# A change to a kernel

A Trainium2 kernel in raw Bass. Each change is traced through the code before it is run; then its result is given, and at the end why.

## The inputs

From the reference program:

~~~python
kernel_name = 'mk_gnn_resnorm_d4_gnn_r64_21f854'
~~~

The reference program's inputs, by name, type and shape:

~~~text
x: float32 [100000, 64]
src: int32 [50000]
dst: int32 [50000]
edge_attr_16: float32 [50000, 16]
edge_type_32: int32 [50000]
edge_weight: float32 [50000]
edge_weight_n2: float32 [50000]
L0_gnn_Wq: float32 [4, 16, 16]
L0_gnn_Wk: float32 [4, 16, 16]
L0_gnn_Wv: float32 [4, 16, 16]
L1_gnn_l1_wq: float32 [64, 128]
L1_gnn_l1_bq: float32 [128]
L1_gnn_l1_wk: float32 [64, 128]
L1_gnn_l1_bk: float32 [128]
L1_gnn_l1_wv: float32 [64, 128]
L1_gnn_l1_bv: float32 [128]
L1_gnn_l1_ws: float32 [64, 64]
L1_gnn_l1_bs: float32 [64]
L1_gnn_l2_wq: float32 [64, 128]
L1_gnn_l2_bq: float32 [128]
L1_gnn_l2_wk: float32 [64, 128]
L1_gnn_l2_bk: float32 [128]
L1_gnn_l2_wv: float32 [64, 128]
L1_gnn_l2_bv: float32 [128]
L1_gnn_l2_ws: float32 [64, 64]
L1_gnn_l2_bs: float32 [64]
L2_gnn_basis: float32 [30, 64, 64]
L2_gnn_coeff: float32 [32, 30]
L2_gnn_self_weight: float32 [64, 64]
L2_gnn_bias: float32 [64]
L3_gnn_W_msg: float32 [2, 144, 128]
L3_gnn_b_msg: float32 [2, 128]
L3_gnn_W_ih: float32 [2, 192, 128]
L3_gnn_W_hh: float32 [2, 192, 64]
L3_gnn_b_ih: float32 [2, 192]
L3_gnn_b_hh: float32 [2, 192]
~~~

## The kernel

This version passes the check below. Parts that the changes do not touch are left out, as marked.

~~~python
from contextlib import ExitStack
import concourse.bass as bass
from concourse import mybir
F32 = mybir.dt.float32
I32 = mybir.dt.int32
ALU = mybir.AluOpType
ACT = mybir.ActivationFunctionType
AX = mybir.AxisListType.X
P = 128
SLOTS = 4
GROUP = P * SLOTS
ROWS = 8
CHUNK = P * ROWS
CROWS = 4
CCHUNK = P * CROWS
BIG = 1e30
NOWHERE = 1 << 20
EPS = 1e-5
# ... lines 19 to 24 stand in the diff
RANK_CHUNK = 896
ZCOLS = 3584
def wait(eng, sem, value):
# ... lines 28 to 51 stand in the diff
    def __call__(self, ins):
        self.n += 1
        ins.then_inc(self.sem, 1)
        self.eng.wait_ge(self.sem, self.n)
def gnn_kernel(nc, x, src, dst, attr, etype, ew, ew2, Wq0, Wk0, Wv0, wq, bq, wk, bk, wv, bv, ws, bs,
               basis, coeff, self_w, rel_bias, Wmsg, bmsg, Wih, Whh, bih, bhh, out):
    N, D = x.shape
    E = src.shape[0]
    NA = attr.shape[1]
    H0, FH = Wq0.shape[0], Wq0.shape[1]
    H1 = wq[0].shape[1] // D
    NREL, NB = coeff.shape
    NPAIR = NREL // 2
# ... lines 65 to 67 left out
    EP = NG * GROUP
    EC = EP // P
    NCH = -(-N // CHUNK)
    NCH += NCH % 2
    NP = NCH * CHUNK
    NCC = NP // CCHUNK
    AW = D + 32
    EW = D + NA + 1
    PARTS, REST = E // EC, E % EC
    LAST_PARTS = (N - (NCH - 1) * CHUNK) // ROWS
# ... lines 78 to 84 stand in the diff
        prep_only = ExitStack()
        def sb(name, shape, dt=F32, life=ctx):
            return life.enter_context(nc.sbuf_tensor(name, shape, dt))
        def sem(name):
            return ctx.enter_context(nc.semaphore(name))
        def pair(name, shape, dt=F32, n=2):
            return [sb(f"{name}{k}", shape, dt) for k in range(n)]
        def sems(name, n=2):
            return [sem(f"{name}{k}") for k in range(n)]
# ... lines 94 to 98 left out
        aggw = dram("aggw", (NP, AW))
        meta_d, attr_d = dram("meta_d", (EP, META)), dram("attr_d", (EP, NA))
        srec_d, satt_d, key_d = dram("srec_d", (EP, META)), dram("satt_d", (EP, NA)), dram("key_d", (EP,))
        srcf_d, type_d, same_d = (dram(n, (EP,)) for n in ("srcf_d", "type_d", "same_d"))
        tgt_d = dram("tgt_d", (EP + 2,))
        logit_d, coef_d = dram("logit_d", (H1, EP)), dram("coef_d", (H1, EP))
        xst_d = dram("xst_d", (NG, D, GROUP))
        relw_d = dram("relw_d", (NREL, D * D))
# ... lines 107 to 112 stand in the diff
        qkv_w = sb("qkv_w", [D, 3 * D])
        wk_t, wq_t = pair("wk_t", [P, P]), pair("wq_t", [P, P])
        wv_t = pair("wv_t", [D, P])
# ... lines 116 to 121 stand in the diff
        rel_id = sb("rel_id", [P, NPAIR])
        gate_w = pair("gate_w", [P, GI])
# ... lines 124 to 130 stand in the diff
        flag, flag_i = sb("flag", [P, 1]), sb("flag_i", [1, 1], I32)
        sc_a, sc_b, sc_c = (sb(n, [P, H1, EC]) for n in ("sc_a", "sc_b", "sc_c"))
        end_col, in_col = sb("end_col", [P, H1]), sb("in_col", [P, H1])
        end_row, in_row = sb("end_row", [H1, P]), sb("in_row", [H1, P + 1])
        def once(name, shape, dt=F32):
            return sb(name, shape, dt, prep_only)
# ... lines 137 to 159 left out
        sameb = epair("sameb", [P, GROUP])
# ... lines 161 to 163 left out
        prod = epair("prod", [P, GROUP])
# ... lines 165 to 167 left out
        eq = epair("eq", [P, SLOTS, GROUP])
        junk = esb("junk", [P, SLOTS, GROUP])
        cnt, gap, shift = epair("cnt", [P, SLOTS]), epair("gap", [P, SLOTS]), epair("shift", [P, SLOTS])
        q_t, qk_t, msg_t = epair("q_t", [P, SLOTS, D]), epair("qk_t", [P, SLOTS, D]), epair("msg_t", [P, SLOTS, D])
# ... lines 172 to 181 stand in the diff
        ps = ctx.enter_context(nc.psum_tensor("ps", [P, 8, 512], F32))
        phase_done = sem("phase_done")
        ends_of = {}
        def phase_end(eng, name):
            n = ends_of.setdefault(name, len(ends_of) + 1)
            eng.drain().then_inc(phase_done, 1)
            eng.wait_ge(phase_done, 5 * n)
        def steady(eng):
            eng.wait_ge(const_ready, 1)
        def spread(flat, parts):
            return flat.unsqueeze(0).broadcast_to([parts, flat.shape[0]])
        def group_of(flat, i, k):
            return flat[bass.ds((UNROLL * i + k) * GROUP, GROUP)]
# ... lines 195 to 198 left out
        def slot_of(t, j):
            return t.rearrange("f (p j) -> f j p", j=SLOTS)[:, j, :]
        const_ready, in_ready, w_ready, dve_step = (sem(n) for n in ("const_ready", "in_ready", "w_ready", "dve_step"))
        raw_ready, pe_turned, act_moved, rel_stored = (
            sem(n) for n in ("raw_ready", "pe_turned", "act_moved", "rel_stored"))
        w_late = sem("w_late")
        agg0_zero, tables_zero = sem("agg0_zero"), sem("tables_zero")
        flag_sum, flag_set = sem("flag_sum"), sem("flag_set")
        sort_key, sort_in, sort_counted, sort_staged, sort_put, sort_back = (
            sem(n) for n in ("sort_key", "sort_in", "sort_counted", "sort_staged", "sort_put", "sort_back"))
        tgt_stored, tgt_in, recs_stored = sem("tgt_stored"), sem("tgt_in"), sem("recs_stored")
        end_ready, end_turned = sem("end_ready"), sem("end_turned")
        said = {}
        def consts(pool):
            g = nc.gpsimd
            n = [0]
            def const(ins):
                n[0] += 1
# ... lines 217 to 224 stand in the diff
            const(g.memset(stops[0:1, 0:1], -1.0))
            const(g.memset(stops[0:1, 1:2], -2.0))
            said["blank"] = n[0]
            const(g.affine_select(out=ident[:], in_=ident[:], compare_op=ALU.not_equal, fill=1.0, base=0,
                                  pattern=[[-1, P]], channel_multiplier=1))
            const(g.affine_select(out=later[:], in_=later[:], compare_op=ALU.is_gt, fill=0.0, base=0,
                                  pattern=[[-1, SLOTS], [1, GROUP]], channel_multiplier=-SLOTS))
            const(g.memset(head_sum[0:D, 0:1], float(D) ** -0.5))
            const(g.memset(head_sum[D:P, 1:2], float(D) ** -0.5))
            const(g.iota(trash[:], pattern=[[1, SLOTS]], base=NP, channel_multiplier=SLOTS,
                         allow_small_or_imprecise_dtypes=True))
            const(g.iota(rel_id[0:D, :], pattern=[[2, NPAIR]], base=0, channel_multiplier=0,
                         allow_small_or_imprecise_dtypes=True))
            const(g.iota(rel_id[D:P, :], pattern=[[2, NPAIR]], base=1, channel_multiplier=0,
# ... lines 239 to 246 stand in the diff
            sp.wait_ge(const_ready, said["blank"])
            for t, flat, at in ((dst_i, dst, 0), (src_i, src, 0), (type_i, etype, 0), (w1_t, ew, 0),
                                (w2_t, ew2, 0), (next_i, dst, 1)):
                sp.dma_start(t[0:PARTS, :], flat[at:at + PARTS * EC].rearrange("(p c) -> p c", c=EC)) \
                  .then_inc(in_ready, 16)
                sp.dma_start(t[PARTS:PARTS + 1, 0:REST - at], flat[at + PARTS * EC:E].unsqueeze(0)) \
# ... lines 253 to 255 left out
            sp.dma_start(att[PARTS:PARTS + 1, 0:REST, :], attr[PARTS * EC:E, :].unsqueeze(0)).then_inc(in_ready, 16)
            n = [0]
            def put(to, of):
                n[0] += 1
                with nc.allow_non_contiguous_dma(reason="small weights"):
                    sp.dma_start(to, of).then_inc(w_ready, 16)
# ... lines 262 to 328 left out
        def prep_scalar(act):
# ... lines 330 to 337 left out
            for r in range(2):
# ... lines 339 to 343 left out
                a.copy(whhT[r][:], ps[0:D, 2, 0:GI]).then_inc(act_moved, 1)
                act.wait_ge(pe_turned, 2 * r + 2)
                a.copy(gate_w[r][:], ps[:, 3, 0:GI])
                a.copy(gate_v[r][0:NA + 1, 0:GI], ps[0:NA + 1, 4, 0:GI]).then_inc(act_moved, 1)
            act.wait_ge(pe_turned, 5)
            a.copy(coeffT[:], ps[0:NB, 5, 0:NREL]).then_inc(act_moved, 1)
            for c in range(NBC):
                act.wait_ge(pe_turned, 6 + c)
                a.copy(relw_t[:, 512 * c:512 * (c + 1)], ps[0:NREL, 6 + c % 2, :]).then_inc(act_moved, 1)
        rec_i = rec[:].bitcast(I32)
# ... lines 354 to 361 stand in the diff
            st(v.tensor_copy(rec[:, :, M_DSTF], dst_i[:]))
            st(v.tensor_copy(rec[:, :, M_TYPE], type_i[:]))
            st(v.tensor_copy(rec_i[:, :, M_SRC], src_i[:]))
# ... lines 365 to 372 left out
        def unsorted(eng):
            eng.wait_ge(flag_set, 1)
# ... lines 375 to 493 left out
        def order_tensor(pe):
            pe.wait_ge(dve_step, said["ends"])
            for kind in range(4):
                mm = nc.tensor.transpose(ps[0:H1, 0, kind * P:(kind + 1) * P], ends2[:, kind, :], ident[:])
            mm.then_inc(ends_turned, 1)
            seg_scan_tensor(pe, 0, True)
        def order_sync(sp):
# ... lines 501 to 511 left out
            sp.wait_ge(dve_step, said["records"])
            sp.dma_start(flat(same_d), psame[:]).then_inc(recs_stored, 16)
            sp.dma_start(meta_d.rearrange("(p c) k -> p c k", c=EC), rec[:]).then_inc(recs_stored, 16)
# ... lines 515 to 521 stand in the diff
            uses += [(f"e1{r}", NG, dict(loaded=1, gathered=2 * SLOTS, kept=1, extra=1)),
                     (f"e2{r}", NG, dict(loaded=3 + H1, scattered=SLOTS)),
                     (f"n{1 + r}", NCH, dict(loaded=2 + r, stored=1))]
# ... lines 525 to 543 stand in the diff
        def record(k, m):
            return lambda j: meta[k][:, j, m:m + 1].bitcast(I32)
        def rows_of(k):
            return lambda j: idx[k][:, j:j + 1]
        def gather(pool, to, table, column, done):
            steady(pool)
            for j in range(SLOTS):
                nc.gpsimd.indirect_dma_start(
                    to[:, j, 0:D] if to.shape[2] != D else to[:, j, :], None, table,
                    bass.IndirectOffsetOnAxis(ap=column(j), axis=0)).then_inc(done, 16)
        def evac(out_, in_):
            return nc.scalar.copy(out_, in_)
        e0_turned, e0_copied, e0_qkv, e0_q, e0_qk, e0_al, e0_aw, e0_msg, e0_eq, e0_cnt, e0_shift, e0_idx, e0_sum, \
            e0_out = (sem(f"e0_{n}") for n in ("turned", "copied", "qkv", "q", "qk", "al", "aw", "msg", "eq", "cnt",
# ... lines 558 to 560 left out
        def e0_sync(sp):
            def load(i, k):
# ... lines 563 to 566 left out
                sp.dma_start(meta[k][:], group_rec(i, k)).then_inc(loaded[k], 16)
                sp.dma_start(rowb[k][:], spread(group_of(srcf_d, i, k), P)).then_inc(loaded[k], 16)
# ... lines 569 to 571 left out
        def e0_gpsimd(pool):
            pool.wait_ge(agg0_zero, 16 * (NP * D // (P * ZCOLS) + 1))
            def take(i, k):
                pool.wait_ge(loaded[k], landed("loaded", "e0", i, k))
                wait(pool, e0_turned, nth(0, i - 1, k))
                gather(pool, rows[k], x[:, :], record(k, M_DST), gathered[k])
# ... lines 578 to 584 stand in the diff
                        agg0[:, :], bass.IndirectOffsetOnAxis(ap=idx[k][:, j:j + 1], axis=0),
                        outd[k][:, j, :], None, compute_op=ALU.add).then_inc(scattered[k], 16)
            pipeline(pool, NG, take, (3, give))
            wait_all(pool, "scattered", "e0")
        def e0_tensor(pe):
            t = nc.tensor
            def front(i, k):
                pe.wait_ge(gathered[k], landed("gathered", "e0", i, k))
                wait(pe, e0_copied, nth(0, i, k) - 2)
                steady(pe)
                for j in range(SLOTS):
                    mm = t.transpose(ps[0:D, k % 2, j * P:(j + 1) * P], rows[k][:, j, 0:D], ident[:])
                mm.then_inc(e0_turned, 1)
            def middle(i, k):
# ... lines 599 to 602 left out
                for j in range(SLOTS):
                    mm = t.matmul(qkv_ps[k % 2][:, j, 0:3 * D], turn[k][0:D, j * P:(j + 1) * P], qkv_w[:],
                                  start=True, stop=True)
                mm.then_inc(e0_qkv, 1)
            def back(i, k):
# ... lines 608 to 611 left out
                for j in range(SLOTS):
                    for m in range(SLOTS):
                        mm = t.matmul(ps[:, 6 + k % 2, j * D:(j + 1) * D], slot_of(eq[k][:, m, :], j),
# ... lines 615 to 617 left out
        def e0_scalar(act):
            def front(i, k):
# ... lines 620 to 626 left out
            def back(i, k):
# ... lines 628 to 670 left out
            sem(f"e1_{n}") for n in ("turned", "copied", "qk", "k", "prod", "sum", "logit"))
        def e1_sync(sp, r):
            def load(i, k):
# ... lines 674 to 684 left out
        def e1_tensor(pe, r):
            t = nc.tensor
            def front(i, k):
# ... lines 688 to 690 left out
                for j in range(SLOTS):
                    mm = t.transpose(ps[:, k % 2, j * P:(j + 1) * P], rows[k][:, j, :], ident[:])
# ... lines 693 to 698 left out
            def back(i, k):
# ... lines 700 to 703 left out
        def e1_scalar(act, r):
            def front(i, k):
# ... lines 706 to 718 left out
            def back(i, k):
# ... lines 720 to 775 left out
        def e2_sync(sp, r):
            def load(i, k):
# ... lines 778 to 789 left out
        def e2_tensor(pe, r):
            t = nc.tensor
            def front(i, k):
# ... lines 793 to 795 left out
            def back(i, k):
# ... lines 797 to 799 left out
                for j in range(SLOTS):
                    mm = t.matmul(ps[:, 2 + k % 2, j * D:(j + 1) * D], slot_of(scan[k][:], j), head_mean[:],
# ... lines 802 to 804 left out
        def run_scan(dve, i, k, rows_, of, done, r):
            dve.wait_ge(done, nth(r, i, k) - 1) if not (isinstance(i, int) and nth(r, i, k) == 1) else None
            nc.vector.tensor_tensor_scan(scan[k][0:rows_, :], sameb[k][0:rows_, :], of,
                                         scan[k - 1][0:rows_, GROUP - 1:GROUP], ALU.mult, ALU.add) \
              .then_inc(done, 1)
# ... lines 810 to 820 left out
        def e2_scalar(act, r):
            def back(i, k):
# ... lines 823 to 827 left out
        def e2_gpsimd(pool, r):
# ... lines 829 to 833 left out
            wait_all(pool, "scattered", f"e2{r}")
        e3_twice, e3_turned, e3_copied, e3_masked, e3_used, e3_msg, e3_scan, e3_sum, e3_out, e3_idx = (
            sem(f"e3_{n}") for n in ("twice", "turned", "copied", "masked", "used", "msg", "scan", "sum", "out", "idx"))
        def e3_sync(sp):
            def load(i, k):
                wait(sp, gathered[k], landed("gathered", "e3", i - 1, k))
                steady(sp)
                wait(sp, e3_scan, nth(0, i - 1, k))
                steady(sp)
                wait(sp, e3_out, nth(0, i - 1, k))
# ... lines 844 to 850 stand in the diff
                pool.wait_ge(loaded[k], landed("loaded", "e3", i, k))
                wait(pool, e3_turned, nth(0, i - 1, k))
                gather(pool, rows[k], x2[:, :], record(k, M_SRC), gathered[k])
# ... lines 854 to 857 left out
            wait_all(pool, "scattered", "e3")
        def e3_tensor(pe):
            t = nc.tensor
            def front(i, k):
# ... lines 862 to 864 left out
                for j in range(SLOTS):
                    mm = t.transpose(ps[:, k % 2, j * P:(j + 1) * P], rows[k][:, j, :], ident[:])
                mm.then_inc(e3_turned, 1)
# ... lines 868 to 883 stand in the diff
            def front(i, k):
                act.wait_ge(gathered[k], landed("gathered", "e3", i, k))
                evac(rows[k][:, :, D:P], rows[k][:, :, 0:D]).then_inc(e3_twice, 1)
                act.wait_ge(e3_turned, nth(0, i, k))
                wait(act, e3_used, NPAIR * nth(0, i - 1, k))
                evac(in_order(turn[k][:]), to_row(ps[:, k % 2, :])).then_inc(e3_copied, 1)
            pipeline(act, NG, front)
        def e3_vector(dve):
            v = nc.vector
            def mask(i, k):
                dve.wait_ge(e3_copied, nth(0, i, k))
                dve.wait_ge(loaded[k], landed("loaded", "e3", i, k))
                for m in range(NPAIR):
                    if m >= 4:
                        dve.wait_ge(e3_used, (nth(0, i, k) - 1) * NPAIR + m - 3)
                    else:
                        wait(dve, e3_used, (nth(0, i, k) - 1) * NPAIR + m - 3)
                    v.scalar_tensor_tensor(prod[m % UNROLL][:], rowb[k][:], rel_id[:, m:m + 1], turn[k][:],
                                           ALU.is_equal, ALU.mult).then_inc(e3_masked, 1)
# ... lines 903 to 909 stand in the diff
                dve.wait_ge(e3_sum, nth(0, i, k))
                dve.wait_ge(e3_idx, nth(0, i, k))
                v.tensor_tensor(outd[k][:], ps[:, 4 + k % 2, 0:SLOTS * D].rearrange("p (j d) -> p j d", j=SLOTS),
                                meta[k][:, :, M_RDEG].unsqueeze(2).broadcast_to([P, SLOTS, D]), ALU.mult) \
                 .then_inc(e3_out, 1)
            pipeline(dve, NG, (1, mask), (2, add), (3, back))
        e4_turned, e4_copied, e4_scan, e4_sum, e4_out, e4_idx = (
            sem(f"e4_{n}") for n in ("turned", "copied", "scan", "sum", "out", "idx"))
        def e4_sync(sp, r):
            def load(i, k):
# ... lines 920 to 923 left out
                wait(sp, gathered[k], landed("gathered", f"e4{r}", i - 1, k))
# ... lines 925 to 943 left out
        def e4_tensor(pe, r):
            t = nc.tensor
            def front(i, k):
# ... lines 947 to 949 left out
                for j in range(SLOTS):
                    mm = t.transpose(ps[0:AW, k % 2, j * P:(j + 1) * P], roww[k][:, j, :], ident[:])
                mm.then_inc(e4_turned, 1)
            def back(i, k):
# ... lines 954 to 956 left out
                for j in range(SLOTS):
                    mm = t.transpose(ps[:, 2 + k % 2, j * AW:(j + 1) * AW], slot_of(scan[k][0:AW, :], j),
# ... lines 959 to 961 left out
        def e4_scalar(act, r):
            def front(i, k):
                act.wait_ge(e4_turned, nth(r, i, k))
                wait(act, e4_scan, nth(r, i - 1, k))
                evac(in_order(turn[k][0:AW, :]), to_row(ps[0:AW, k % 2, :])).then_inc(e4_copied, 1)
            def back(i, k):
                act.wait_ge(e4_sum, nth(r, i, k))
                wait(act, scattered[k], landed("scattered", f"e4{r}", i - 1, k))
# ... lines 970 to 972 left out
        def e4_vector(dve, r):
            def add(i, k):
                dve.wait_ge(e4_copied, nth(r, i, k))
                dve.wait_ge(loaded[k], landed("loaded", f"e4{r}", i, k))
                wait(dve, e4_sum, nth(r, i - 1, k))
                run_scan(dve, i, k, AW, turn[k][0:AW, :], e4_scan, r)
                wait(dve, scattered[k], landed("scattered", f"e4{r}", i - 1, k))
# ... lines 980 to 989 stand in the diff
            return sum(HAS_LINEAR[:r]) * NCH + UNROLL * i + k + 1
        def nd_nrm(r, i, k):
            return sum(HAS_NORM[:r]) * NCH + UNROLL * i + k + 1
        def chunk_of(table, i, k, parts=P):
            return table[bass.ds((UNROLL * i + k) * CHUNK, parts * ROWS), :].rearrange("(p c) d -> p c d", c=ROWS)
        def node_sync(sp, r, a, g, res):
            def load(i, k):
                wait(sp, nd_y, nd(r, i - 1, k))
                last = r == 0 and isinstance(i, int) and UNROLL * i + k == NCH - 1
                parts = LAST_PARTS if last else P
                for t, of in ((node_a[k], a), (node_g[k], g), (node_r[k], res)):
                    if of is not None:
                        n = parts if of is x else P
                        sp.dma_start(t[0:n], chunk_of(of, i, k, n)).then_inc(loaded[k], 16)
            pipeline(sp, NCH, load)
        def node_tensor(pe, r):
            t = nc.tensor
            w, b = lin_w[r - 1], lin_b[r - 1]
            def front(i, k):
                pe.wait_ge(loaded[k], landed("loaded", f"n{r}", i, k))
                wait(pe, nd_copied, nd_lin(r, i, k) - 2)
                for c in range(0, ROWS, 2):
                    mm = t.transpose(ps[:, k % 2, c * D:(c + 2) * D], node_a[k][:, c:c + 2, :].rearrange("p c d -> p (c d)"),
                                     ident[:])
                mm.then_inc(nd_turned, 1)
            def back(i, k):
                pe.wait_ge(nd_copied, nd_lin(r, i, k))
                wait(pe, nd_y, nd(r, i, k) - 2)
                t.matmul(ps[:, 2 + k % 2, :], ones_row[:], b[:], start=True, stop=False, skip_group_check=True)
                for c in range(0, ROWS, 2):
                    mm = t.matmul(ps[:, 2 + k % 2, c * D:(c + 2) * D], node_t[k][:, c:c + 2, :].rearrange("p c d -> p (c d)"),
                                  w[:], start=False, stop=True, skip_group_check=True)
                mm.then_inc(nd_mm, 1)
            pipeline(pe, NCH, front, back)
        def node_scalar(act, r):
            def front(i, k):
                act.wait_ge(nd_turned, nd_lin(r, i, k))
                wait(act, nd_mm, nd_lin(r, i - 1, k))
                evac(node_t[k][:].rearrange("p c d -> p (c d)"), ps[:, k % 2, :]).then_inc(nd_copied, 1)
            def square(i, k):
# ... lines 1030 to 1036 stand in the diff
                y = node_y[k] if HAS_NORM[r] else node_o[k]
                dve.wait_ge(loaded[k], landed("loaded", f"n{r}", i, k))
                if not HAS_NORM[r]:
                    wait(dve, stored[k], landed("stored", f"n{r}", i - 1, k))
                if HAS_LINEAR[r]:
                    dve.wait_ge(nd_mm, nd_lin(r, i, k))
                mm = ps[:, 2 + k % 2, :].rearrange("p (c d) -> p c d", d=D)
                if r == 0:
                    v.tensor_tensor(y[:], node_r[k][:], node_g[k][:], ALU.add).then_inc(nd_y, 1)
                elif r == 1:
                    v.tensor_tensor(y[:], mm, node_g[k][:], ALU.add).then_inc(nd_y, 1)
                else:
                    v.tensor_tensor(node_p[k][:], mm, node_g[k][:], ALU.add).then_inc(nd_part, 1)
                    dve.wait_ge(nd_part, (r - 2) * NCH + UNROLL * i + k + 1)
                    v.tensor_tensor(y[:], node_p[k][:], node_r[k][:] if r == 2 else node_a[k][:], ALU.add) \
                     .then_inc(nd_y, 1)
                if HAS_NORM[r]:
                    center(dve, k, y, nd_y, nd(r, i, k), nd_nrm(r, i, k))
# ... lines 1055 to 1063 stand in the diff
            dve.wait_ge(y_ready, ready)
            v.tensor_reduce(node_s[k][:, 0:rows_], y[:], AX, ALU.add).then_inc(nd_s, 1)
            dve.wait_ge(nd_s, n)
            v.scalar_tensor_tensor(node_c[k][:, 0:rows_, :], node_s[k][:, 0:rows_].unsqueeze(2).broadcast_to([P, rows_, D]),
                                   -1.0 / D, y[:], ALU.mult, ALU.add).then_inc(nd_c, 1)
        def variance(dve, k, rows_, n):
            dve.wait_ge(nd_q, n)
            nc.vector.tensor_reduce(node_v[k][:, 0:rows_], node_q[k][:, 0:rows_, :], AX, ALU.add).then_inc(nd_v, 1)
# ... lines 1072 to 1078 stand in the diff
                pool.wait_ge(nd_w, done[0])
                steady(pool)
            pool.wait_ge(nd_v, n)
            steady(pool)
            step(g.tensor_scalar(var, node_v[k][:, 0:rows_], D * EPS, None, ALU.add))
            step(g.tensor_scalar(root_.bitcast(I32), var.bitcast(I32), -0.5, float(0x5f3759df), ALU.mult, ALU.add))
            for _ in range(NEWTON):
                step(g.tensor_tensor(work, root_, root_, ALU.mult))
                step(g.tensor_tensor(work, work, var, ALU.mult))
# ... lines 1088 to 1097 stand in the diff
            def store(i, k):
                if HAS_NORM[r]:
                    pool.wait_ge(nd_o, nd_nrm(r, i, k))
                else:
# ... lines 1102 to 1136 stand in the diff
                k = u % 2
                pe.wait_ge(gc_dh, gc(r, i, u))
                wait(pe, gc_copied, gc(r, i, u) - 2)
                for c in range(CROWS):
                    t.transpose(ps[:, k % 2, c * P:(c + 1) * P], cell_in[u][:, c, 0:P], ident[:])
                    mm = t.transpose(ps[0:96, 2 + k % 2, c * P:(c + 1) * P], cell_in[u][:, c, P:P + 96], ident[:])
                mm.then_inc(gc_turned, 1)
            def gates(i, u):
                k = u % 2
                pe.wait_ge(gc_copied, gc(r, i, u))
                wait(pe, gc_pre, gc(r, i, u) - 2)
                for c in range(CROWS):
                    t.matmul(gate_ps[k][:, c, :], cell_u[k][:, c * P:(c + 1) * P], gate_v[r][:],
                             start=True, stop=False, skip_group_check=True)
# ... lines 1151 to 1157 stand in the diff
                k = u % 2
                act.wait_ge(gc_turned, gc(r, i, u))
                wait(act, gc_mm, gc(r, i, u) - 2)
                evac(cell_t[k][:], ps[:, k % 2, :])
                evac(cell_u[k][:], ps[0:96, 2 + k % 2, :]).then_inc(gc_copied, 1)
            def gates(i, u):
                k = u % 2
                act.wait_ge(gc_mm, gc(r, i, u))
                wait(act, gc_zd, gc(r, i, u) - 2)
                a.activation(cell_rz[k][:], gate_ps[k][:, :, 0:2 * D], ACT.Sigmoid).then_inc(gc_rz, 1)
            def new(i, u):
                k = u % 2
                act.wait_ge(gc_pre, gc(r, i, u))
                wait(act, gc_h, gc(r, i, u) - 2)
# ... lines 1172 to 1181 stand in the diff
                dve.wait_ge(loaded[u], landed("loaded", f"c{r}", i, u))
                v.tensor_tensor(cell_in[u][:, :, 0:D], cell_in[u][:, :, H_AT:H_AT + D],
                                cell_in[u][:, :, DEG_AT:DEG_AT + 1].broadcast_to([P, CROWS, D]), ALU.mult) \
                 .then_inc(gc_dh, 1)
            def gates(i, u):
                k = u % 2
                dve.wait_ge(gc_rz, gc(r, i, u))
                v.tensor_tensor(cell_q[k][:], cell_rz[k][:, :, 0:D], gate_ps[k][:, :, GI:GI + D], ALU.mult) \
                 .then_inc(gc_rn, 1)
                dve.wait_ge(gc_rn, gc(r, i, u))
                wait(dve, gc_n, gc(r, i, u) - 2)
                v.tensor_tensor(cell_p[k][:], cell_q[k][:], gate_ps[k][:, :, 2 * D:GI], ALU.add).then_inc(gc_pre, 1)
            def finish(i, u):
                k = u % 2
                to = cell_o[u] if r == 0 else cell_h[k]
                dve.wait_ge(gc_n, gc(r, i, u))
                v.tensor_tensor(cell_d[k][:], cell_in[u][:, :, H_AT:H_AT + D], cell_n[k][:], ALU.subtract) \
                 .then_inc(gc_d, 1)
                dve.wait_ge(gc_d, gc(r, i, u))
                v.tensor_tensor(cell_z[k][:], cell_rz[k][:, :, D:2 * D], cell_d[k][:], ALU.mult).then_inc(gc_zd, 1)
                dve.wait_ge(gc_zd, gc(r, i, u))
                if r == 0:
                    wait(dve, stored[u], landed("stored", "c0", i - 1, u))
                v.tensor_tensor(to[:], cell_n[k][:], cell_z[k][:], ALU.add).then_inc(gc_h, 1)
                if r == 1:
# ... lines 1207 to 1237 stand in the diff
        @block.gpsimd
        def _(pool):
            consts(pool)
            sort_gpsimd(pool)
# ... lines 1242 to 1264 left out
        def _(dve):
# ... lines 1266 to 1293 left out
        def _(sp):
# ... lines 1295 to 1321 left out
        def _(pe):
# ... lines 1323 to 1347 left out
        def _(act):
# ... lines 1349 to 1396 left out
~~~

## The check

Each version is built for the chip and then run in the instruction-level simulator with its race detector on. The run must end, and the outputs must be finite and agree with the reference within bounds. A version can fail by a data race, a semaphore race, a deadlock, NaN or inf, wrong values, a read of memory that it has not written, or a refusal by the build. The simulator fills memory that was never written with NaN and refuses most reads of bytes that still belong to an earlier tile. The race detector takes semaphore waits and drains, with what follows from them, as order. Queue order serves between TensorE's matmuls and transposes, except in the row-tile case below; on another engine it does not order a compute instruction's write after an earlier compute instruction's read, whatever the distance. It also counts as data races, when nothing orders them, two engines on one PSUM bank and 32-partition quadrant, reads included; two matmuls from different row tiles of one tiling mode into one bank and quadrant; and two Pool instructions in which different Q7 cores both read or both write the same 16 partitions, the cores being counted from each operand's start partition. A wait on an engine's compute instruction covers its earlier compute instructions. Most reads of SBUF or PSUM bytes last written under another tensor's name are refused, padding included.

## Change 1, to the kernel above

~~~diff
--- before.py
+++ after.py
@@ -19,6 +19,7 @@
 META = 8
 M_SRC, M_DST, M_LAST, M_W, M_SRCF, M_DSTF, M_RDEG, M_TYPE = range(META)
 UNROLL = 4
+CELL_UNROLL = 8
 PEEL = 2
 NEWTON = 3
 ROOT_STEPS = 2 + 4 * NEWTON
@@ -28,24 +29,24 @@
     if isinstance(value, int) and value <= 0:
         return
     eng.wait_ge(sem, value)
-def pipeline(eng, items, *stages, tail=0):
+def pipeline(eng, items, *stages, unroll=UNROLL):
     stages = [s if isinstance(s, tuple) else (n, s) for n, s in enumerate(stages)]
-    loops = items // UNROLL - tail
+    loops = items // unroll
     def step(i, u):
         for d, stage in stages:
-            back = -((u - d) // UNROLL)
+            back = -((u - d) // unroll)
             at = i - back
-            if isinstance(at, int) and not 0 <= UNROLL * i + u - d < items:
+            if isinstance(at, int) and not 0 <= unroll * i + u - d < items:
                 continue
-            stage(at, u - d + back * UNROLL)
+            stage(at, u - d + back * unroll)
     for i in range(PEEL):
-        for u in range(UNROLL):
+        for u in range(unroll):
             step(i, u)
     with eng.Fori(PEEL, loops) as i:
-        for u in range(UNROLL):
+        for u in range(unroll):
             step(i, u)
-    for n in range(UNROLL * loops, items + max(d for d, _ in stages)):
-        step(n // UNROLL, n % UNROLL)
+    for n in range(unroll * loops, items + max(d for d, _ in stages)):
+        step(n // unroll, n % unroll)
 class Steps:
     def __init__(self, eng, sem):
         self.eng, self.sem, self.n = eng, sem, 0
@@ -78,7 +79,7 @@
     C_FULL, C_PARTS = N // CCHUNK, N % CCHUNK // CROWS
     NBC = D * D // 512
     assert (N - (NCH - 1) * CHUNK) % ROWS == 0 and 0 < LAST_PARTS <= P and N % CROWS == 0
-    assert D == 64 and H0 * FH == D and H1 * D == P and NA == 16 and NCC % 4 == 0 and REST > 1
+    assert D == 64 and H0 * FH == D and H1 * D == P and NA == 16 and NCC % CELL_UNROLL and C_FULL // CELL_UNROLL == NCC // CELL_UNROLL and REST > 1
     assert N + NOWHERE < 1 << 24 and EP % RANK_CHUNK == 0 and NP * D % (P * ZCOLS) == 0
     ctx = ExitStack()
     with ctx:
@@ -107,6 +108,7 @@
         ident = sb("ident", [P, P])
         later = sb("later", [P, SLOTS, GROUP])
         trash = sb("trash", [P, SLOTS])
+        eps_col = sb("eps_col", [P, 1])
         ones_row, ones_col = sb("ones_row", [1, P]), sb("ones_col", [P, 1])
         stops = sb("stops", [1, 2])
         zeros = sb("zeros", [P, ZCOLS])
@@ -116,6 +118,7 @@
         bias_t = sb("bias_t", [P, 2, 3])
         head_sum = sb("head_sum", [P, H1])
         head_mean = sb("head_mean", [P, D])
+        half_sum = sb("half_sum", [P, D])
         lin_w = pair("lin_w", [P, P], n=3)
         lin_b = pair("lin_b", [1, ROWS * D], n=3)
         rel_w = sb("rel_w", [P, NPAIR, D])
@@ -124,7 +127,6 @@
         gate_v = pair("gate_v", [96, 4 * D])
         roww = pair("roww", [P, SLOTS, AW], n=UNROLL)
         scan = pair("scan", [P, GROUP], n=UNROLL)
-        cell_in = pair("cell_in", [P, CROWS, D + AW + D], n=4)
         psame, nsame, pneg, nneg = (sb(n, [P, EC]) for n in ("psame", "nsame", "pneg", "nneg"))
         ends2 = sb("ends2", [P, 4, H1])
         ends_row = sb("ends_row", [H1, 4, P])
@@ -172,10 +174,15 @@
         al_t, aw_t = epair("al_t", [P, SLOTS, H0]), epair("aw_t", [P, SLOTS, H0])
         logit = epair("logit", [H1, GROUP])
         edge_only.close()
-        node_a, node_g, node_r = (pair(n, [P, ROWS, D], n=UNROLL) for n in ("node_a", "node_g", "node_r"))
-        node_t, node_p, node_y = (pair(n, [P, ROWS, D], n=UNROLL) for n in ("node_t", "node_p", "node_y"))
-        node_c, node_q, node_o = (pair(n, [P, ROWS, D], n=UNROLL) for n in ("node_c", "node_q", "node_o"))
+        node_c, node_q = (pair(n, [P, ROWS, D], n=UNROLL) for n in ("node_c", "node_q"))
         node_s, node_v, node_i = (pair(n, [P, ROWS], n=UNROLL) for n in ("node_s", "node_v", "node_i"))
+        node_e, node_w = (pair(n, [P, ROWS], n=UNROLL) for n in ("node_e", "node_w"))
+        node_only = ExitStack()
+        node_a, node_g, node_r, node_t, node_p, node_y, node_o = (
+            [sb(f"{n}{k}", [P, ROWS, D], F32, node_only) for k in range(UNROLL)]
+            for n in ("node_a", "node_g", "node_r", "node_t", "node_p", "node_y", "node_o"))
+        node_only.close()
+        cell_in = pair("cell_in", [P, CROWS, D + AW + D], n=CELL_UNROLL)
         cell_t, cell_u = pair("cell_t", [P, CROWS * P]), pair("cell_u", [96, CROWS * P])
         cell_rz = pair("cell_rz", [P, CROWS, 2 * D])
         H_AT, S_AT, E_AT, DEG_AT = D + AW, D, 2 * D, 2 * D + NA
@@ -217,8 +224,8 @@
                 ins.then_inc(const_ready, 1)
                 pool.wait_ge(const_ready, n[0])
             const(g.memset(zeros[:], 0.0))
-            blank = [(ident, 0.0), (later, 1.0), (ones_row, 1.0), (ones_col, 1.0), (qkv_w, 0.0), (head_sum, 0.0)]
-            blank += [(t, 0.0) for t in wk_t + wq_t + gate_v + lin_w + roww + cell_in + scan]
+            blank = [(ident, 0.0), (later, 1.0), (ones_row, 1.0), (ones_col, 1.0), (eps_col, EPS), (qkv_w, 0.0), (head_sum, 0.0)]
+            blank += [(t, 0.0) for t in wk_t + wq_t + gate_v + lin_w + roww + scan]
             blank += [(dst_i, N), (next_i, N), (src_i, 0), (type_i, 0), (w1_t, 0.0), (w2_t, 0.0), (att, 0.0)]
             for t, v in blank:
                 const(g.memset(t[:], v))
@@ -239,8 +246,6 @@
                          allow_small_or_imprecise_dtypes=True))
             for t in roww:
                 const(g.memset(t[:, :, D + NA:D + NA + 1], 1.0))
-            for t in cell_in:
-                const(g.memset(t[:, :, DEG_AT + 1:DEG_AT + 3], 1.0))
             said["const"] = n[0]
         N_LOADS = 14
         def prep_sync(sp):
@@ -354,8 +359,8 @@
         def prep_vector(dve, st):
             v = nc.vector
             dve.wait_ge(const_ready, said["const"])
-            st(v.tensor_tensor(head_mean[:], ident[:, 0:D], ident[:, D:P], ALU.add))
-            st(v.tensor_scalar(head_mean[:], head_mean[:], 1.0 / H1, None, ALU.mult))
+            st(v.tensor_tensor(half_sum[:], ident[:, 0:D], ident[:, D:P], ALU.add))
+            st(v.tensor_scalar(head_mean[:], half_sum[:], 1.0 / H1, None, ALU.mult))
             dve.wait_ge(in_ready, 16 * N_LOADS)
             st(v.tensor_tensor(rec[:, :, M_W], w1_t[:], w2_t[:], ALU.mult))
             st(v.tensor_copy(rec[:, :, M_SRCF], src_i[:]))
@@ -515,7 +520,7 @@
             sp.wait_ge(recs_stored, 80)
         def nth(r, i, k):
             return r * NG + UNROLL * i + k + 1
-        kinds = {n: sems(n, UNROLL) for n in ("loaded", "gathered", "scattered", "stored", "kept", "extra")}
+        kinds = {n: sems(n, CELL_UNROLL) for n in ("loaded", "gathered", "scattered", "stored", "kept", "extra")}
         loaded, gathered, scattered, stored, kept, extra = kinds.values()
         uses = [("e0", NG, dict(loaded=2, gathered=SLOTS, scattered=SLOTS)), ("n0", NCH, dict(loaded=2, stored=1))]
         for r in range(2):
@@ -525,19 +530,20 @@
         uses += [("e3", NG, dict(loaded=3, gathered=SLOTS, scattered=SLOTS)), ("n3", NCH, dict(loaded=2, stored=1))]
         for r in range(2):
             uses += [(f"e4{r}", NG, dict(loaded=3, gathered=SLOTS, scattered=SLOTS)),
-                     (f"c{r}", NCC, dict(loaded=2, stored=1, extra=r))]
-        base, total = {}, {(kind, k): 0 for kind in kinds for k in range(UNROLL)}
-        for phase, items, counts in uses:
+                     (f"c{r}", NCC, dict(loaded=2, stored=1, extra=r), CELL_UNROLL)]
+        base, total = {}, {(kind, k): 0 for kind in kinds for k in range(CELL_UNROLL)}
+        for phase, items, counts, *unroll in uses:
+            slots = unroll[0] if unroll else UNROLL
             for kind, n in counts.items():
-                for k in range(UNROLL):
-                    mine = len(range(k, items, UNROLL))
+                for k in range(slots):
+                    mine = len(range(k, items, slots))
                     base[kind, phase, k] = (total[kind, k], n, mine)
                     total[kind, k] += n * mine
         def landed(kind, phase, i, k):
             before, n, _ = base[kind, phase, k]
             return 16 * (before + n * (i + 1))
         def wait_all(eng, kind, phase):
-            for k in range(UNROLL):
+            for k in [k for k in range(CELL_UNROLL) if (kind, phase, k) in base]:
                 eng.wait_ge(kinds[kind][k], landed(kind, phase, base[kind, phase, k][2] - 1, k))
         def two(k):
             return k % 2
@@ -578,7 +584,7 @@
             def give(i, k):
                 pool.wait_ge(e0_out, nth(0, i, k))
                 pool.wait_ge(e0_idx, nth(0, i, k))
-                wait(pool, scattered[k - 1], landed("scattered", "e0", i if k else i - 1, (k - 1) % UNROLL))
+                wait(pool, scattered[(k - 1) % UNROLL], landed("scattered", "e0", i if k else i - 1, (k - 1) % UNROLL))
                 steady(pool)
                 for j in range(SLOTS):
                     nc.gpsimd.indirect_dma_start(
@@ -844,7 +850,7 @@
                 steady(sp)
                 sp.dma_start(meta[k][:], group_rec(i, k)).then_inc(loaded[k], 16)
                 sp.dma_start(rowb[k][:], spread(group_of(type_d, i, k), P)).then_inc(loaded[k], 16)
-                sp.dma_start(sameb[k][0:D, :], spread(group_of(same_d, i, k), D)).then_inc(loaded[k], 16)
+                sp.dma_start(sameb[k][:], spread(group_of(same_d, i, k), P)).then_inc(loaded[k], 16)
             pipeline(sp, NG, load)
         def e3_gpsimd(pool):
             def take(i, k):
@@ -868,16 +874,18 @@
             def middle(i, k):
                 wait(pe, e3_scan, nth(0, i, k) - 2)
                 for m in range(NPAIR):
+                    half = m % 2
                     pe.wait_ge(e3_masked, (nth(0, i, k) - 1) * NPAIR + m + 1)
-                    mm = t.matmul(ps[0:D, 2 + k % 2, :], rel_w[:, m, :], prod[m % UNROLL][:],
-                                  start=(m == 0), stop=(m == NPAIR - 1))
+                    mm = t.matmul(ps[half * D:(half + 1) * D, 2 + k % 2, :], rel_w[:, m, :], prod[m % UNROLL][:],
+                                  start=(m < 2), stop=(m >= NPAIR - 2))
                     mm.then_inc(e3_used, 1)
             def back(i, k):
                 pe.wait_ge(e3_scan, nth(0, i, k))
                 wait(pe, e3_out, nth(0, i, k) - 2)
                 steady(pe)
                 for j in range(SLOTS):
-                    mm = t.transpose(ps[:, 4 + k % 2, j * D:(j + 1) * D], slot_of(scan[k][0:D, :], j), ident[0:D, 0:D])
+                    mm = t.matmul(ps[:, 4 + k % 2, j * D:(j + 1) * D], slot_of(scan[k][:], j), half_sum[:],
+                                  start=True, stop=True)
                 mm.then_inc(e3_sum, 1)
             pipeline(pe, NG, (0, front), (1, middle), (2, back))
         def e3_scalar(act):
@@ -903,7 +911,7 @@
             def add(i, k):
                 dve.wait_ge(e3_used, NPAIR * nth(0, i, k))
                 wait(dve, e3_sum, nth(0, i - 1, k))
-                run_scan(dve, i, k, D, ps[0:D, 2 + k % 2, :], e3_scan, 0)
+                run_scan(dve, i, k, P, ps[:, 2 + k % 2, :], e3_scan, 0)
             def back(i, k):
                 wait(dve, scattered[k], landed("scattered", "e3", i - 1, k))
                 v.tensor_copy(idx[k][:], meta[k][:, :, M_LAST].bitcast(I32)).then_inc(e3_idx, 1)
@@ -980,10 +988,9 @@
                 nc.vector.tensor_copy(idx[k][:], meta[k][:, :, M_LAST].bitcast(I32)).then_inc(e4_idx, 1)
             pipeline(dve, NG, add)
         HAS_LINEAR, HAS_NORM = (0, 1, 1, 1), (1, 0, 1, 1)
-        nd_turned, nd_copied, nd_mm, nd_part, nd_y, nd_s, nd_c, nd_q, nd_v, nd_i, nd_o = (
-            sem(f"nd_{n}") for n in ("turned", "copied", "mm", "part", "y", "s", "c", "q", "v", "i", "o"))
+        nd_turned, nd_copied, nd_mm, nd_part, nd_y, nd_s, nd_c, nd_q, nd_v, nd_i, nd_o, nd_e = (
+            sem(f"nd_{n}") for n in ("turned", "copied", "mm", "part", "y", "s", "c", "q", "v", "i", "o", "e"))
         nd_w = sem("nd_w")
-        node_e, node_w = (pair(n, [P, ROWS], n=UNROLL) for n in ("node_e", "node_w"))
         def nd(r, i, k):
             return r * NCH + UNROLL * i + k + 1
         def nd_lin(r, i, k):
@@ -1030,7 +1037,13 @@
                 act.wait_ge(nd_c, nd_nrm(r, i, k))
                 wait(act, nd_v, nd_nrm(r, i - 1, k))
                 nc.scalar.activation(node_q[k][:], node_c[k][:], ACT.Square).then_inc(nd_q, 1)
-            pipeline(act, NCH, *([(0, front)] if HAS_LINEAR[r] else []), *([(2, square)] if HAS_NORM[r] else []))
+            def root(i, k):
+                act.wait_ge(nd_v, nd_nrm(r, i, k))
+                wait(act, nd_i, nd_nrm(r, i - 1, k))
+                nc.scalar.activation(node_e[k][:], node_v[k][:], ACT.Sqrt, bias=eps_col[:, 0:1], scale=1.0 / D) \
+                  .then_inc(nd_e, 1)
+            pipeline(act, NCH, *([(3, root)] if HAS_NORM[r] else []), *([(0, front)] if HAS_LINEAR[r] else []),
+                     *([(2, square)] if HAS_NORM[r] else []))
         def node_vector(dve, r):
             v = nc.vector
             def add(i, k):
@@ -1055,9 +1068,11 @@
             def spread_of(i, k):
                 variance(dve, k, ROWS, nd_nrm(r, i, k))
             def scale(i, k):
+                dve.wait_ge(nd_e, nd_nrm(r, i, k))
+                v.reciprocal(node_i[k][:], node_e[k][:]).then_inc(nd_i, 1)
                 wait(dve, stored[k], landed("stored", f"n{r}", i - 1, k))
-                norm(dve, k, node_o[k], nd_nrm(r, i, k))
-            pipeline(dve, NCH, *([(3, scale), (2, spread_of), (1, add)] if HAS_NORM[r] else [(1, add)]))
+                norm(dve, k, node_o[k], nd_nrm(r, i, k), 1.0)
+            pipeline(dve, NCH, *([(4, scale), (2, spread_of), (1, add)] if HAS_NORM[r] else [(1, add)]))
         def center(dve, k, y, y_ready, ready, n):
             v = nc.vector
             rows_ = y.shape[1]
@@ -1072,7 +1087,7 @@
         def inverse_root(pool, k, rows_, n):
             g = nc.gpsimd
             var, root_, work = (t[k][:, 0:rows_] for t in (node_e, node_i, node_w))
-            done = [(n - 1) * ROOT_STEPS]
+            done = [(n - 1 - sum(HAS_NORM) * NCH) * ROOT_STEPS]
             def step(ins):
                 done[0] = done[0] + 1
                 ins.then_inc(nd_w, 1)
@@ -1088,10 +1103,10 @@
                 step(g.tensor_scalar(work, work, -0.5, 1.5, ALU.mult, ALU.add))
                 step(g.tensor_tensor(root_, root_, work, ALU.mult))
             g.engine_nop().then_inc(nd_i, 1)
-        def norm(dve, k, to, n):
+        def norm(dve, k, to, n, factor):
             rows_ = to.shape[1]
             dve.wait_ge(nd_i, n)
-            nc.vector.scalar_tensor_tensor(to[:], node_c[k][:, 0:rows_, :], float(D) ** 0.5,
+            nc.vector.scalar_tensor_tensor(to[:], node_c[k][:, 0:rows_, :], factor,
                                            node_i[k][:, 0:rows_].unsqueeze(2).broadcast_to([P, rows_, D]),
                                            ALU.mult, ALU.mult).then_inc(nd_o, 1)
         def node_gpsimd(pool, r, to):
@@ -1102,35 +1117,41 @@
                     pool.wait_ge(nd_y, nd(r, i, k))
                 steady(pool)
                 pool.dma_start(chunk_of(to, i, k), node_o[k][:]).then_inc(stored[k], 16)
-            def root(i, k):
-                wait(pool, nd_o, nd_nrm(r, i - 1, k))
-                inverse_root(pool, k, ROWS, nd_nrm(r, i, k))
-            pipeline(pool, NCH, *([root, store] if HAS_NORM[r] else [store]))
+            pipeline(pool, NCH, store)
             wait_all(pool, "stored", f"n{r}")
         gc_dh, gc_turned, gc_copied, gc_mm, gc_rz, gc_rn, gc_pre, gc_n, gc_d, gc_zd, gc_h, gc_y = (
             sem(f"gc_{n}") for n in ("dh", "turned", "copied", "mm", "rz", "rn", "pre", "n", "d", "zd", "h", "y"))
+        gc_blank = sem("gc_blank")
         cell_n, cell_p, cell_d, cell_z = (pair(n, [P, CROWS, D]) for n in ("cell_n", "cell_p", "cell_d", "cell_z"))
         cell_q, cell_h, cell_y = (pair(n, [P, CROWS, D]) for n in ("cell_q", "cell_h", "cell_y"))
-        cell_o = pair("cell_o", [P, CROWS, D], n=UNROLL)
-        cell_r = pair("cell_r", [P, CROWS, D], n=4)
+        cell_o = pair("cell_o", [P, CROWS, D], n=CELL_UNROLL)
+        cell_r = pair("cell_r", [P, CROWS, D], n=CELL_UNROLL)
         gate_ps = [ps[:, 4 + 2 * k:6 + 2 * k, :].rearrange("p b n -> p (b n)").rearrange("p (c n) -> p c n", c=CROWS)
                    for k in range(2)]
         def gc(r, i, u):
-            return r * NCC + UNROLL * i + u + 1
+            return r * NCC + CELL_UNROLL * i + u + 1
         def cell_chunk(table, i, u, parts=P):
-            return table[bass.ds((UNROLL * i + u) * CCHUNK, parts * CROWS), :].rearrange("(p c) d -> p c d", c=CROWS)
+            return table[bass.ds((CELL_UNROLL * i + u) * CCHUNK, parts * CROWS), :].rearrange("(p c) d -> p c d", c=CROWS)
+        def cell_blank(pool, r):
+            n = 2 * CELL_UNROLL * r
+            for t in cell_in:
+                for at, to, value in ((DEG_AT + 1, DEG_AT + 3, 1.0), (DEG_AT + 3, H_AT, 0.0)):
+                    n += 1
+                    nc.gpsimd.memset(t[:, :, at:to], value).then_inc(gc_blank, 1)
+                    pool.wait_ge(gc_blank, n)
         def cell_sync(sp, r, h):
+            sp.wait_ge(gc_blank, 2 * CELL_UNROLL * (r + 1))
             def load(i, u):
-                wait(sp, gc_h, gc(r, i, u) - 4)
+                wait(sp, gc_h, gc(r, i, u) - CELL_UNROLL)
                 steady(sp)
                 sp.dma_start(cell_in[u][:, :, H_AT:H_AT + D], cell_chunk(h, i, u)).then_inc(loaded[u], 16)
-                sp.dma_start(cell_in[u][:, :, S_AT:S_AT + EW], aggw[bass.ds((UNROLL * i + u) * CCHUNK, CCHUNK), 0:EW]
+                sp.dma_start(cell_in[u][:, :, S_AT:S_AT + EW], aggw[bass.ds((CELL_UNROLL * i + u) * CCHUNK, CCHUNK), 0:EW]
                              .rearrange("(p c) d -> p c d", c=CROWS)).then_inc(loaded[u], 16)
                 if r == 1:
-                    wait(sp, gc_y, UNROLL * i + u + 1 - 4)
+                    wait(sp, gc_y, CELL_UNROLL * i + u + 1 - CELL_UNROLL)
                     steady(sp)
                     sp.dma_start(cell_r[u][:], cell_chunk(x3, i, u)).then_inc(extra[u], 16)
-            pipeline(sp, NCC, load)
+            pipeline(sp, NCC, load, unroll=CELL_UNROLL)
         def cell_tensor(pe, r):
             t = nc.tensor
             def turn_in(i, u):
@@ -1151,7 +1172,7 @@
                     mm = t.matmul(gate_ps[k][:, c, 0:GI], cell_t[k][:, c * P:(c + 1) * P], gate_w[r][:],
                                   start=False, stop=True, skip_group_check=True)
                 mm.then_inc(gc_mm, 1)
-            pipeline(pe, NCC, turn_in, gates)
+            pipeline(pe, NCC, turn_in, gates, unroll=CELL_UNROLL)
         def cell_scalar(act, r):
             a = nc.scalar
             def copy(i, u):
@@ -1172,10 +1193,10 @@
                 a.activation(cell_n[k][:], cell_p[k][:], ACT.Tanh).then_inc(gc_n, 1)
             def square(i, u):
                 k = u % 2
-                act.wait_ge(nd_c, sum(HAS_NORM) * NCH + UNROLL * i + u + 1)
-                wait(act, nd_v, sum(HAS_NORM) * NCH + UNROLL * i + u + 1 - 2)
+                act.wait_ge(nd_c, sum(HAS_NORM) * NCH + CELL_UNROLL * i + u + 1)
+                wait(act, nd_v, sum(HAS_NORM) * NCH + CELL_UNROLL * i + u + 1 - 2)
                 a.activation(node_q[k][:, 0:CROWS, :], node_c[k][:, 0:CROWS, :], ACT.Square).then_inc(nd_q, 1)
-            pipeline(act, NCC, copy, gates, new, *([square] if r == 1 else []))
+            pipeline(act, NCC, copy, gates, new, *([(4, square)] if r == 1 else []), unroll=CELL_UNROLL)
         def cell_vector(dve, r):
             v = nc.vector
             def scale_in(i, u):
@@ -1207,31 +1228,32 @@
                     dve.wait_ge(gc_h, gc(r, i, u))
                     dve.wait_ge(extra[u], landed("extra", "c1", i, u))
                     v.tensor_tensor(cell_y[k][:], cell_h[k][:], cell_r[u][:], ALU.add).then_inc(gc_y, 1)
-                    center(dve, k, cell_y[k], gc_y, UNROLL * i + u + 1, sum(HAS_NORM) * NCH + UNROLL * i + u + 1)
+                    center(dve, k, cell_y[k], gc_y, CELL_UNROLL * i + u + 1, sum(HAS_NORM) * NCH + CELL_UNROLL * i + u + 1)
             def scale(i, u):
                 k = u % 2
                 wait(dve, stored[u], landed("stored", "c1", i - 1, u))
-                norm(dve, k, cell_o[u], sum(HAS_NORM) * NCH + UNROLL * i + u + 1)
+                norm(dve, k, cell_o[u], sum(HAS_NORM) * NCH + CELL_UNROLL * i + u + 1, float(D) ** 0.5)
             def spread_of(i, u):
-                variance(dve, u % 2, CROWS, sum(HAS_NORM) * NCH + UNROLL * i + u + 1)
-            pipeline(dve, NCC, *([(4, spread_of)] if r == 1 else []), (0, scale_in), (2, gates), (3, finish),
-                     *([(4, scale)] if r == 1 else []))
+                variance(dve, u % 2, CROWS, sum(HAS_NORM) * NCH + CELL_UNROLL * i + u + 1)
+            pipeline(dve, NCC, *([(5, spread_of)] if r == 1 else []), (0, scale_in), (2, gates), (3, finish),
+                     *([(6, scale)] if r == 1 else []), unroll=CELL_UNROLL)
         def cell_gpsimd(pool, r, to):
+            cell_blank(pool, r)
             def store(i, u):
                 if r == 0:
                     pool.wait_ge(gc_h, gc(r, i, u))
                     steady(pool)
                     pool.dma_start(cell_chunk(to, i, u), cell_o[u][:]).then_inc(stored[u], 16)
                     return
-                pool.wait_ge(nd_o, sum(HAS_NORM) * NCH + UNROLL * i + u + 1)
-                n = UNROLL * i + u if isinstance(i, int) else 0
+                pool.wait_ge(nd_o, sum(HAS_NORM) * NCH + CELL_UNROLL * i + u + 1)
+                n = CELL_UNROLL * i + u if isinstance(i, int) else 0
                 parts = P if n < C_FULL else C_PARTS if n == C_FULL else 0
                 if parts:
                     pool.dma_start(cell_chunk(to, i, u, parts), cell_o[u][0:parts]).then_inc(stored[u], 16)
             def root(i, u):
-                wait(pool, nd_o, sum(HAS_NORM) * NCH + UNROLL * i + u + 1 - 2)
-                inverse_root(pool, u % 2, CROWS, sum(HAS_NORM) * NCH + UNROLL * i + u + 1)
-            pipeline(pool, NCC, *([store] if r == 0 else [(3, root), (5, store)]), tail=0 if r == 0 else 2)
+                wait(pool, nd_o, sum(HAS_NORM) * NCH + CELL_UNROLL * i + u + 1 - 2)
+                inverse_root(pool, u % 2, CROWS, sum(HAS_NORM) * NCH + CELL_UNROLL * i + u + 1)
+            pipeline(pool, NCC, *([store] if r == 0 else [(3, root), (5, store)]), unroll=CELL_UNROLL)
             wait_all(pool, "stored", f"c{r}")
         conv_in = (x1, h1)
         block = ctx.enter_context(nc.Block())
~~~

### Trace

1. Hunks in order.
- `CELL_UNROLL = 8`; `pipeline` takes `unroll` and loses `tail`.
- The assert now asks `NCC % 8` nonzero and `C_FULL // 8 == NCC // 8`.
- New persistent `eps_col`, `half_sum`; `cell_in` moves to the shared region with 8 slots; seven node arrays go into `node_only`, closed before the cell tensors; `node_e`, `node_w` move up.
- Consts: `eps_col` added, `cell_in` memsets removed. `half_sum` feeds `head_mean`.
- Semaphore lists get 8 entries; `base`, `total`, `wait_all` follow.
- e0: index `(k - 1) % UNROLL`.
- e3: `sameb` on 128 partitions, relation matmuls alternate between partition halves of bank 2+k%2, scan on P rows, back is a matmul with `half_sum`.
- Node phases: `Sqrt` on ScalarE and reciprocal on VectorE replace the Pool root; scale moves to 4.
- Cell phases: `cell_blank`, `gc_blank`, 8 slots, square 3 to 4, spread_of 4 to 5, scale 4 to 6.

2. Pipeline. `NP * D % (P * ZCOLS) == 0` gives NCH a multiple of 7; with NCH even and NCC = 2·NCH not divisible by 8, NCH is 14, 42, 70, 98 and so on. For NCH=14: NCC=28, loops=3, peel is steps 0..15, the loop is i=2, the epilogue is n=24 up to 27 plus the depth. At u=0, d=6: back=1, at=i-1, slot 2, item 8(i-1)+2 = 8i-6. Correct. The epilogue index is an int, so partial stores are chosen by number. In the loop n=0 gives P parts; its items lie below 8·loops, and the assert puts that at or below C_FULL. Closed.

3. Space. The cell tensors take 28672 (`cell_in`) + 12288 + 14336 + 8192 + 8192 = 71680 B over the 57344 B of `node_only`. Before, node arrays and cell tensors stood one after another at about 108 KB, where now `node_c`, `node_q` and the larger of the two take about 88 KB. `cell_in` also leaves persistent space. Space falls.

4. Are all `cell_in` bytes written under their name? H_AT=160, DEG_AT=144, width 224. DVE writes 0..63, the aggw load 64..144 (EW=81), `cell_blank` 145..146 and 147..159, the h load 160..223. All covered. e41 may reuse those bytes, and `cell_blank(pool, 1)` repeats the memsets. Pool reaches 16 in r=0 and 32 in r=1; SP waits 16·(r+1). Closed by `sp.wait_ge(gc_blank, 2 * CELL_UNROLL * (r + 1))`.

5. Completion counts. For NCC=28 slots 0..3 get 4 items and 4..7 get 3, as `len(range(k, items, slots))` counts. `wait_all` takes only slots in `base`. The e0 edit avoids `scattered[-1]` meaning slot 7. Other scatter routines are left out at the relevant lines, so nothing is concluded there.

6. e3. Even m writes partitions 0..63, odd m 64..127. `start=(m < 2)` starts each half once. The Trainium skill's PSUM page says the clear covers only the bank and the quadrants written, so m=1 does not clear the bits of m=0. Both operands span all 128 rows, so there is only one row tile. The scan runs rows 0..127; `sameb[k][:]` is now loaded on P. The initial column of `scan[3]` has rows 64..127 from the const memset or later scans, under its name. `half_sum[p, d]` is 1 where p mod 64 is d, so the last matmul transposes and adds both halves. `wait(pe, e3_scan, ... - 2)` guards the bank. Closed.

7. Node norm. Sqrt(v/D + EPS), reciprocal, factor 1.0: correct. `node_c` has 4 slots: on DVE, item n is centred at step n+1 and item n-4 is scaled at step n, earlier. `node_e` is guarded by `wait(act, nd_i, ...)` one slot round back; `node_v` is overwritten by item n at step n+2, after scale(n-4) waited `nd_e`. ScalarE root(n) at step n+3 needs `nd_v` from DVE step n+2, so no cycle arises. `eps_col` was written in the const phase.

8. Counters in c1. Node phases now raise `nd_i` by one on DVE per normed item, total `sum(HAS_NORM) * NCH`, the base used in c1. `nd_w` starts at zero there, and `done` subtracts the same total; 2+4·3=14 steps match `ROOT_STEPS`. Closed.

9. Cell loads: `wait(sp, gc_h, gc(r, i, u) - CELL_UNROLL)` protects an 8-slot `cell_in`; gc_h follows gc_n, gc_pre, gc_rz, gc_mm and gc_turned, so PE has read it. `cell_r[u]` is guarded by `gc_y` minus 8 and `cell_o[u]` by `stored[u]`.

10. Does the new c1 schedule deadlock? DVE step s runs spread_of(s-5), scale_in(s), gates(s-2), finish(s-3), scale(s-6). Spread_of(n) at n+5 needs ScalarE step n+4: copy(n+4), gates(n+3), new(n+2), square(n). These need scale_in(n+4), finish(n+1), gates(n+2), finish(n), all by DVE step n+4. Scale(n) at n+6 needs Pool root(n), which needs `nd_v(n)` from n+5 and `nd_o(n-2)` from n+4; store(n-3) ahead of it needs `nd_o(n-3)` from n+3. It advances.

11. Do two-slot buffers survive the later stages? In the cell phase `k = u % 2`, so `node_c` uses slots 0 and 1 only although four exist. Finish(n) at DVE step n+3 runs `center`, which writes `node_c[k][:, 0:rows_, :]`. Scale(n-2), same parity, runs at step n-2+6 = n+4. The write comes first.
Hand trip: item 0 is centred into `node_c[0]` at step 3, item 1 into `node_c[1]` at step 4, item 2 into `node_c[0]` at step 5. Scale(0) runs at step 6 and reads `node_c[0]`, which is item 2. Before the change scale(0) ran at step 4. Can a wait hold back the second centring? `center` waits `y_ready` and `nd_s`, finish waits gc_n, gc_d, gc_zd, gc_h and extra; none is `nd_o`. Both instructions stand in this program order on DVE.

12. Is that overwrite a race instead? Square(0) on ScalarE read `node_c[0]` before step 5's write, because spread_of(0) opens step 5 with `dve.wait_ge(nd_q, n)`. Between the write for item 2 and the read in scale(0), finish(3) of step 6 waits on its own gc_d, gc_zd and gc_h; a wait on an engine's compute instruction covers its earlier compute instructions. The next write, item 4 at step 7, follows scale(0) with the same kind of waits between. The order is established, only wrong.

13. Remaining two-slot buffers. `node_v[k]`: spread_of(n+2) at step n+7 follows scale(n) at n+6, which waited `nd_i(n)`, so Pool has read it. `node_q[k]`: square waits `nd_v` of n-2. `node_i[k]` and `node_e[k]`: root waits `nd_o` of n-2, so scale(n) gets item n's own root. The result is item n+2's centred rows times item n's inverse root, stored in item n's rows. Both factors are finite. A middle trip does the same; only the last two items escape, having no successor.

14. Weighing. Steps 2 to 10 and 13 leave no hang, unwritten read or unordered pair in the printed lines. Step 11 is certain on every schedule: nearly all output rows of c1 hold another chunk's centred rows times their own item's inverse root. The forecast is finite but wrong outputs.

Verdict before the run: it gives wrong values (chance of passing: 4 in 100).

### Result

The version failed with a data race.

~~~text
RaceCondition: Single-core race (core 0)
READ(node_c1) without proper synchronization with prior op WRITE(node_c1) which is DVE instruction #10412, but this READ is only synchronized with DVE instructions through #10411.
Prior Instruction I-10041 : DVE TensorScalarPtr wait:S[nd_s]>=490 out=[dt.float32@node_c1_set:[[512, 128], [1, 256]]] in=[dt.float32@node_s1_set:[[8, 128], [1, 4], [0, 64]], -0.015625, dt.float32@cell_y1_set:[[256, 128], [1, 256]]] op0=AluOpType.mult reverse0=False op1=AluOpType.add reverse1=False apply_transpose=False is_tensor_scalar_addr=False is_scalar_tensor_tensor=True is_tensor_tensor_scan=False negate_second_output=False  update:S[nd_c]++1
Current Instruction I-10049 : DVE TensorScalarPtr wait:S[nd_i]>=488 out=[dt.float32@cell_o1_set:[[256, 128], [1, 256]]] in=[dt.float32@node_c1_set:[[512, 128], [1, 256]], 8, dt.float32@node_i1_set:[[8, 128], [1, 4], [0, 64]]] op0=AluOpType.mult reverse0=False op1=AluOpType.mult reverse1=False apply_transpose=False is_tensor_scalar_addr=False is_scalar_tensor_tensor=True is_tensor_tensor_scan=False negate_second_output=False  update:S[nd_o]++1
~~~

## Trying a fix

Step 11: the earlier write of `node_c1` waits `nd_s>=490`, the later read `nd_i>=488`, so `center` is two items ahead of `scale`. Step 12's covering waits likely lapse after the last `finish`. The repair must give `node_c` four slots; its companions follow `u % UNROLL`.

~~~diff
--- before.py
+++ after.py
@@ -1193,5 +1193,5 @@
                 a.activation(cell_n[k][:], cell_p[k][:], ACT.Tanh).then_inc(gc_n, 1)
             def square(i, u):
-                k = u % 2
+                k = u % UNROLL
                 act.wait_ge(nd_c, sum(HAS_NORM) * NCH + CELL_UNROLL * i + u + 1)
                 wait(act, nd_v, sum(HAS_NORM) * NCH + CELL_UNROLL * i + u + 1 - 2)
@@ -1229,11 +1229,11 @@
                     dve.wait_ge(extra[u], landed("extra", "c1", i, u))
                     v.tensor_tensor(cell_y[k][:], cell_h[k][:], cell_r[u][:], ALU.add).then_inc(gc_y, 1)
-                    center(dve, k, cell_y[k], gc_y, CELL_UNROLL * i + u + 1, sum(HAS_NORM) * NCH + CELL_UNROLL * i + u + 1)
+                    center(dve, u % UNROLL, cell_y[k], gc_y, CELL_UNROLL * i + u + 1, sum(HAS_NORM) * NCH + CELL_UNROLL * i + u + 1)
             def scale(i, u):
-                k = u % 2
+                k = u % UNROLL
                 wait(dve, stored[u], landed("stored", "c1", i - 1, u))
                 norm(dve, k, cell_o[u], sum(HAS_NORM) * NCH + CELL_UNROLL * i + u + 1, float(D) ** 0.5)
             def spread_of(i, u):
-                variance(dve, u % 2, CROWS, sum(HAS_NORM) * NCH + CELL_UNROLL * i + u + 1)
+                variance(dve, u % UNROLL, CROWS, sum(HAS_NORM) * NCH + CELL_UNROLL * i + u + 1)
             pipeline(dve, NCC, *([(5, spread_of)] if r == 1 else []), (0, scale_in), (2, gates), (3, finish),
                      *([(6, scale)] if r == 1 else []), unroll=CELL_UNROLL)
@@ -1253,5 +1253,5 @@
             def root(i, u):
                 wait(pool, nd_o, sum(HAS_NORM) * NCH + CELL_UNROLL * i + u + 1 - 2)
-                inverse_root(pool, u % 2, CROWS, sum(HAS_NORM) * NCH + CELL_UNROLL * i + u + 1)
+                inverse_root(pool, u % UNROLL, CROWS, sum(HAS_NORM) * NCH + CELL_UNROLL * i + u + 1)
             pipeline(pool, NCC, *([store] if r == 0 else [(3, root), (5, store)]), unroll=CELL_UNROLL)
             wait_all(pool, "stored", f"c{r}")
~~~

Item n+4 reuses `node_c` slot n at step n+7, after `scale(n)` at n+6, and `finish(n+4)` waits on later VectorE work first. `scale(n)` reaches its own centring through `nd_i`, `nd_v`, `nd_q` and `nd_c`. All five arrays already have `UNROLL` slots, and 4 divides 8, so space and semaphore counts stay. The waits two items back remain sufficient. A second fault in the tail or a wrong value is the remaining risk; a pass is likely. Chance of passing: 88 in 100.

The patched version passed the check.

The run confirms that the four-slot index ends the reported race and passes; it was not run on a chip, and no run tested the hunks apart. It cures the fault and keeps the change's stages, but the waits two items back are stricter than four slots need. "All five arrays" is false: seven take the index. "must" is too strong: `(5, scale)` listed before `(3, finish)` would likely do, untried.

## Why change 1 failed

The rule is the check's: on VectorE, queue order alone does not order a read after a write; a wait or a drain that covers the write must stand between them. Before the change, `(4, scale)` read each slot one step before its next centring, and its wait reached its own item's centring. Here the race exposes a wrong overwrite. A chip would be harmed: by the code's own order, scale(n) reads item n+2's rows.

The trace in hindsight. Step 11 found the slot reuse. Step 12 went wrong: "Between the write for item 2 and the read in scale(0), finish(3) of step 6 waits on its own gc_d, gc_zd and gc_h", closed with "The order is established, only wrong". That was tested on an early trip and taken to hold for all.

`pipeline` skips a stage when `not 0 <= unroll * i + u - d < items`. In the tail, the step that scales item NCC-3 would need finish(NCC), which is skipped. Step 13 itself noted that only the last two items escape, so item NCC-3 is still overwritten, by the last item. The remaining waits of that step, spread_of's `nd_q` for item NCC-2 and scale's `stored` for item NCC-11 and `nd_i` for item NCC-3, do not reach the last `node_c` write.

Step 14's claim that no "unordered pair" is left in the printed lines falls with it. The wrong values it predicted follow from the code, but the race stopped the run first, so that comparison was not run. The patched version passed it.

To carry over. When a software-pipelined stage is moved deeper, compare its distance from the producing stage with the slot count. Then repeat the ordering argument in the epilogue, where the stage whose waits ordered the pair may be skipped.
